# Conditional exact row-maximum pass (`row_max`) added before each of the two attention stages

A Trainium2 kernel in raw Bass, reviewed for correctness before it was run.

## The reference

~~~python
import numpy as np
import jax
import jax.numpy as jnp
def _softmax(x, axis=-1):
    return jax.nn.softmax(x, axis=axis)
def _gelu(x):
    return jax.nn.gelu(x, approximate=True)
def _silu(x):
    return jax.nn.silu(x)
def _sigmoid(x):
    return jax.nn.sigmoid(x)
def _layernorm(x, axis=-1, eps=1e-05):
    m = jnp.mean(x, axis=axis, keepdims=True)
    v = jnp.var(x, axis=axis, keepdims=True)
    return (x - m) / jnp.sqrt(v + eps)
def _scatter_add(tgt, idx, src, axis=0):
    return tgt.at[idx].add(src)
def _segment_sum(src, seg, n):
    return jax.ops.segment_sum(src, seg, n)
kernel_name = 'mk_seq_postln_d1_jaxref_r4_9c2f24'
def setup_inputs(seed: int=0):
    np.random.seed(seed)
    _w = jnp.asarray
    def _L0_attn_setup():
        import jax, jax.numpy as jnp
        import numpy as np
        D_MODEL = 256
        NUM_HEADS = 16
        BATCH = 2
        SEQ = 512
        def _trunc_normal(key, shape, std):
            return jax.random.truncated_normal(key, -3.0, 3.0, shape, dtype=jnp.float32) * std
        key = jax.random.key(seed)
        kx, kq, kk, kv, ko = jax.random.split(key, 5)
        std = (2.0 / (D_MODEL + D_MODEL)) ** 0.5
        return {'X': jax.random.normal(kx, (BATCH, SEQ, D_MODEL), dtype=jnp.float32), 'q_proj': _trunc_normal(kq, (D_MODEL, D_MODEL), std), 'k_proj': _trunc_normal(kk, (D_MODEL, D_MODEL), std), 'v_proj': _trunc_normal(kv, (D_MODEL, D_MODEL), std), 'o_proj': _trunc_normal(ko, (D_MODEL, D_MODEL), std)}
    _L0_attn_in = _L0_attn_setup()
    def _L0_ffn_setup():
        import jax, jax.numpy as jnp
        import numpy as np
        NUM_HEADS = 16
        TOP_K = 2
        key = jax.random.key(seed)
        ks = jax.random.split(key, 5)
        B, S, D, E = (4, 512, 256, 8)
        scale = 0.02
        return {'x': jax.random.normal(ks[0], (B, S, D), dtype=jnp.float32), 'W_qkv': jax.random.normal(ks[1], (D, 3 * D), dtype=jnp.float32) * scale, 'b_qkv': jnp.zeros((3 * D,), dtype=jnp.float32), 'W_gate': jax.random.normal(ks[2], (D, E), dtype=jnp.float32) * scale, 'b_gate': jnp.zeros((E,), dtype=jnp.float32), 'W_experts': jax.random.normal(ks[3], (E, D, D), dtype=jnp.float32) * scale, 'b_experts': jnp.zeros((E, D), dtype=jnp.float32)}
    _L0_ffn_in = _L0_ffn_setup()
    _d = {'L0_attn_X': _L0_attn_in['X'], 'L0_attn_q_proj': _L0_attn_in['q_proj'], 'L0_attn_k_proj': _L0_attn_in['k_proj'], 'L0_attn_v_proj': _L0_attn_in['v_proj'], 'L0_attn_o_proj': _L0_attn_in['o_proj'], 'L0_ffn_W_qkv': _L0_ffn_in['W_qkv'], 'L0_ffn_b_qkv': _L0_ffn_in['b_qkv'], 'L0_ffn_W_gate': _L0_ffn_in['W_gate'], 'L0_ffn_b_gate': _L0_ffn_in['b_gate'], 'L0_ffn_W_experts': _L0_ffn_in['W_experts'], 'L0_ffn_b_experts': _L0_ffn_in['b_experts']}
    _x0 = _d['L0_attn_X']
    _d['L0_attn_X'] = jax.random.normal(jax.random.fold_in(jax.random.key(seed), 1), (4, 2048, 256), dtype=_x0.dtype)
    del _x0
    return _d
def reference(L0_attn_X, L0_attn_q_proj, L0_attn_k_proj, L0_attn_v_proj, L0_attn_o_proj, L0_ffn_W_qkv, L0_ffn_b_qkv, L0_ffn_W_gate, L0_ffn_b_gate, L0_ffn_W_experts, L0_ffn_b_experts):
    def _L0_attn_ref(X, q_proj, k_proj, v_proj, o_proj):
        import jax, jax.numpy as jnp
        import numpy as np
        D_MODEL = 256
        NUM_HEADS = 16
        BATCH = 2
        SEQ = 512
        def _trunc_normal(key, shape, std):
            return jax.random.truncated_normal(key, -3.0, 3.0, shape, dtype=jnp.float32) * std
        B, S, D = X.shape
        H = NUM_HEADS
        d_k = D // H
        q_w = q_proj.reshape(H, d_k, D)
        k_w = k_proj.reshape(H, d_k, D)
        v_w = v_proj.reshape(H, d_k, D)
        o_w = o_proj.reshape(D, H, d_k).transpose(1, 0, 2)
        q = jnp.einsum('hkd,bsd->bhsk', q_w, X)
        k = jnp.einsum('hkd,bsd->bhsk', k_w, X)
        v = jnp.einsum('hkd,bsd->bhsk', v_w, X)
        scale = 1.0 / jnp.sqrt(jnp.asarray(d_k, dtype=X.dtype))
        scores = jnp.einsum('bhqk,bhsk->bhqs', q, k) * scale
        causal = jnp.tril(jnp.ones((S, S), dtype=bool))
        scores = jnp.where(causal, scores, jnp.asarray(-jnp.inf, dtype=scores.dtype))
        attn = jax.nn.softmax(scores, axis=-1)
        attn_out = jnp.einsum('bhqs,bhsk->bhqk', attn, v)
        return jnp.einsum('hdv,bhsv->bsd', o_w, attn_out)
    def _L0_ffn_ref(x, W_qkv, b_qkv, W_gate, b_gate, W_experts, b_experts):
        import jax, jax.numpy as jnp
        import numpy as np
        NUM_HEADS = 16
        TOP_K = 2
        B, S, D = x.shape
        H = NUM_HEADS
        hd = D // H
        E = W_gate.shape[-1]
        qkv = (x @ W_qkv + b_qkv).reshape(B, S, 3, H, hd)
        q, k, v = (qkv[:, :, 0], qkv[:, :, 1], qkv[:, :, 2])
        attn = jnp.einsum('bqhd,bkhd->bhqk', q, k) / jnp.sqrt(jnp.asarray(hd, x.dtype))
        attn = jax.nn.softmax(attn, axis=-1)
        attn_out = jnp.einsum('bhqk,bkhd->bqhd', attn, v).reshape(B, S, D)
        gate = jax.nn.softmax(x @ W_gate + b_gate, axis=-1)
        top_g, top_i = jax.lax.top_k(gate, TOP_K)
        combine = jnp.sum(jax.nn.one_hot(top_i, E, dtype=x.dtype) * top_g[..., None], axis=2)
        expert_out = jnp.einsum('bsd,edf->bsef', x, W_experts) + b_experts
        moe_out = jnp.einsum('bsef,bse->bsf', expert_out, combine)
        return attn_out + moe_out
    x = L0_attn_X
    x = _layernorm(x + _L0_attn_ref(x, L0_attn_q_proj, L0_attn_k_proj, L0_attn_v_proj, L0_attn_o_proj), axis=-1)
    x = _layernorm(x + _L0_ffn_ref(x, L0_ffn_W_qkv, L0_ffn_b_qkv, L0_ffn_W_gate, L0_ffn_b_gate, L0_ffn_W_experts, L0_ffn_b_experts), axis=-1)
    return x
_drawn_inputs = setup_inputs
def setup_inputs(seed=0):
    import zlib
    import numpy as np
    out = dict(_drawn_inputs(seed))
    spreads = {'L0_ffn_b_qkv': (0.0, 0.1), 'L0_ffn_b_gate': (0.0, 0.1), 'L0_ffn_b_experts': (0.0, 0.33)}
    factors = {'L0_ffn_W_qkv': 4.558}
    for name, (base, spread) in spreads.items():
        noise = np.random.default_rng([zlib.crc32(name.encode()), seed]).standard_normal(out[name].shape)
        drawn = base * np.exp(spread * noise) if base else spread * noise
        out[name] = jnp.asarray(drawn.astype(out[name].dtype))
    for name, factor in factors.items():
        out[name] = (out[name] * factor).astype(out[name].dtype)
    return out
~~~

## The kernel before

This version passed the check below.

Parts that the change does not touch are left out, as marked.

~~~python
from contextlib import ExitStack
import concourse.bass as bass
import numpy as np
from concourse import mybir
F32 = mybir.dt.float32
BF16 = mybir.dt.bfloat16
I32 = mybir.dt.int32
U32 = mybir.dt.uint32
ALU = mybir.AluOpType
ACT = mybir.ActivationFunctionType
AX = mybir.AxisListType
P = 128
B, S, D = 4, 2048, 256
H, E = 16, 8
DK = D // H
G = 4
NG = H // G
QT = 512
NT = S // QT
NKB = S // P
SUB = QT // P
C = D // P
HM = P // DK
PARTS = 3
ROWS = 6 * DK
VW = DK + 1
SCALE = DK ** -0.5
EPS = 1e-5
SHIFT_MAX = 30.0
MASK = -1e30
MARGIN = 1 + 1 / 64
NSC = 3
NPR = 6
N_BLOCKS = B * NT
def at(r, per, c):
    return (r + 1) * per + c
def before(u, n, ring):
# ... lines 38 to 40 left out
    return last + 1 - n
def alone(engine, k):
    engine.wait_ge(k.ident_loaded, 16)
def carry(k):
    k.carried += 1
    k.nc.vector.memset(k.unused[:, k.carried:k.carried + 1], 0.0)
class Build:
    def __init__(self, nc, ctx, args, out):
        self.nc, self.ctx, self.a, self.out = nc, ctx, args, out
        self.ps = ctx.enter_context(nc.psum_tensor("ps", [P, 8, QT], F32))
# ... lines 51 to 56 left out
        self.qs = nc.dram_tensor("q_parts", [B, H, PARTS * DK, S], BF16).ap()
        self.ks = nc.dram_tensor("k_parts", [B, H, PARTS * DK, S], BF16).ap()
        self.ms = nc.dram_tensor("minus_shift", [B, H, S], BF16).ap()
        self.vs = nc.dram_tensor("v_ones", [B, NG, NKB, P, G * VW], F32).ap()
    def sb(self, name, shape, dt, ctx=None):
        return (ctx or self.ctx).enter_context(self.nc.sbuf_tensor(name, shape, dt))
    def sem(self, name, ctx=None):
        return self.ctx.enter_context(self.nc.semaphore(name))
def start(k):
# ... lines 66 to 68 left out
    with nc.Block() as block:
        @block.sync
        def _(sp):
            sp.dma_start(k.ident[:, :], k.a["ident"]).then_inc(loaded, 16)
            sp.wait_ge(loaded, 16)
        @block.vector
        def _(dve):
# ... lines 76 to 78 left out
            nc.vector.memset(k.mhalf[:, :], -0.5).then_inc(zeroed, 1)
            nc.vector.memset(k.flag[:, :], 0).then_inc(zeroed, 1)
            dve.wait_ge(zeroed, 11)
class Projection:
    def __init__(self, k, ctx, layer):
        self.k, self.layer = k, layer
        sb = lambda name, shape, dt: k.sb(f"{name}{layer}", shape, dt, ctx)
# ... lines 86 to 154 left out
    def act_tiles(self, act, r, t):
        nc, ps = self.k.nc, self.k.ps
        for n in range(4):
# ... lines 158 to 162 left out
            act.wait_ge(self.stored_part[n], at(r, 48 * NT, 48 * t))
            nc.scalar.activation(self.part[:, n, 0, :], self.qf[:, n, :], ACT.Copy).then_inc(self.part_ready, 1)
            if n == 0:
                act.wait_ge(self.norm_ready, at(r, NT, t))
            nc.scalar.activation(self.sq[:, n, :], self.qf[:, n, :], ACT.Square).then_inc(self.sq_ready, 1)
    def act_v(self, act, r, t):
        nc, ps = self.k.nc, self.k.ps
        for b in range(2):
# ... lines 171 to 173 left out
            for s in range(2):
                last = nc.scalar.activation(self.v[:, 2 * b + s, :, 0:DK],
                                            ps[:, 4 + b, s * D:(s + 1) * D].rearrange("p (h e) -> p h e", e=DK), ACT.Copy)
            last.then_inc(self.v_copied, 1)
    def dve_v(self, dve, r, t, bias):
        nc, ps = self.k.nc, self.k.ps
        for b in range(2):
# ... lines 181 to 183 left out
            for s in range(2):
                last = nc.vector.tensor_tensor(self.v[:, 2 * b + s, :, 0:DK],
                                               ps[:, 4 + b, s * D:(s + 1) * D].rearrange("p (h e) -> p h e", e=DK),
                                               bias[:, :].rearrange("p (h e) -> p h e", e=DK), ALU.add)
            last.then_inc(self.v_copied, 1)
    def dve_split(self, dve, r, t):
        nc = self.k.nc
        for n in range(4):
            rest = self.rest[:, n % 2, :]
            step = lambda c: at(r, 12 * NT, 12 * t + 3 * n + c)
            dve.wait_ge(self.part_ready, at(r, 4 * NT, 4 * t + n + 1))
            dve.wait_ge(self.split, step(-3))
            nc.vector.tensor_tensor(rest, self.qf[:, n, :], self.part[:, n, 0, :], ALU.subtract).then_inc(self.split, 1)
            dve.wait_ge(self.split, step(1))
            nc.vector.tensor_copy(self.part[:, n, 1, :], rest).then_inc(self.split, 1)
            dve.wait_ge(self.split, step(2))
            nc.vector.tensor_tensor(self.part[:, n, 2, :], rest, self.part[:, n, 1, :], ALU.subtract).then_inc(self.split, 1)
    def dve_norms(self, dve, r, t):
        nc, ps = self.k.nc, self.k.ps
        dve.wait_ge(self.norm_ready, at(r, NT, t + 1))
        if t == 0:
            dve.wait_ge(self.shift_step, at(r, 3, 0))
        nc.vector.tensor_copy(self.qn[:, t * QT:(t + 1) * QT], ps[0:40, 7, :]).then_inc(self.norm_read, 1)
        nc.vector.tensor_reduce(self.kn[:, t:t + 1], ps[0:40, 6, :], AX.X, ALU.max).then_inc(self.norm_read, 1)
        if t == NT - 1:
            dve.wait_ge(self.norm_read, at(r, 2 * NT, 2 * NT))
            nc.vector.tensor_reduce(self.kmax[:, :], self.kn[:, :], AX.X, ALU.max).then_inc(self.shift_step, 1)
            dve.wait_ge(self.shift_step, at(r, 3, 1))
            dve.wait_ge(self.stored_shift, at(r, 32, 0))
            nc.vector.tensor_scalar(self.mshift[:, :], self.qn[:, :], -1.0, self.kmax[:, 0:1], ALU.mult,
                                    ALU.subtract).then_inc(self.shift_step, 1)
            dve.wait_ge(self.shift_step, at(r, 3, 2))
            nc.vector.tensor_reduce(self.least[:, bass.ds(r, 1)], self.mshift[:, :], AX.X, ALU.min).then_inc(self.shift_step, 1)
    def sp_store(self, sp, r, t):
        k = self.k
        for n in range(4):
            dst = (k.qs, k.ks)[n // 2]
            alone(sp, k)
            sp.wait_ge(self.split, at(r, 12 * NT, 12 * t + 3 * n + 3))
            for part in range(PARTS):
                to = dst[bass.ds(r, 1), HM * (n % 2):HM * (n % 2) + HM, part * DK:(part + 1) * DK, t * QT:(t + 1) * QT]
                sp.dma_start(to.rearrange("b h i s -> (b h) i s"), self.part[:, n, part, :]).then_inc(self.stored_part[n], 16)
        for s in range(SUB):
            alone(sp, k)
            sp.wait_ge(self.v_copied, at(r, 2 * NT, 2 * t + s // 2 + 1))
            to = k.vs[bass.ds(r, 1), :, t * SUB + s, :, :].rearrange("b g p e -> p (b g) e")
            sp.dma_start(to, self.v[:, s, :, :].rearrange("p (g j) e -> p g (j e)", g=NG)).then_inc(self.stored_v, 16)
        if t == NT - 1:
            alone(sp, k)
            sp.wait_ge(self.shift_step, at(r, 3, 2))
            for m in range(2):
                to = k.ms[bass.ds(r, 1), m * HM:(m + 1) * HM, :].rearrange("b h s -> (b h) s")
                sp.dma_start(to, self.mshift[32 * m:32 * m + HM, :]).then_inc(self.stored_shift, 16)
    def lead(self, engine, which):
        per = {"pe": ((self.qk_ready, 4 * NT), (self.v_ready, 2 * NT), (self.norm_ready, NT)),
               "act": ((self.qk_copied, 4 * NT), (self.part_ready, 4 * NT), (self.sq_ready, 4 * NT)),
               "dve": ((self.split, 12 * NT), (self.norm_read, 2 * NT), (self.shift_step, 3)),
               "sp": tuple((x, 48 * NT) for x in self.stored_part) + ((self.stored_v, 64 * NT), (self.stored_shift, 32))}
        for s, n in per[which]:
            engine.sem_inc(s, n)
    def sp_end(self, sp):
        for x in self.stored_part:
# ... lines 246 to 248 left out
        sp.wait_ge(self.shift_step, at(B - 1, 3, 3))
        gathered = self.gathered = self.k.sem(f"least_gathered_{self.layer}")
        with self.k.nc.allow_non_contiguous_dma(reason="one number per head and batch"):
            for m in range(2):
                sp.dma_start(self.least_row[0:1, m * B * HM:(m + 1) * B * HM],
                             self.least[32 * m:32 * m + HM, :]).then_inc(gathered, 16)
    def dve_flag(self, dve):
        nc = self.k.nc
        step = self.k.sem(f"flag_step_{self.layer}")
        dve.wait_ge(self.gathered, 32)
        nc.vector.tensor_reduce(self.least1[:, :], self.least_row[:, :], AX.X, ALU.min).then_inc(step, 1)
        dve.wait_ge(step, 1)
        nc.vector.tensor_scalar(self.k.flag[:, self.layer - 1:self.layer], self.least1[:, :], -SHIFT_MAX / SCALE, None,
                                ALU.is_lt).then_inc(step, 1)
        dve.wait_ge(step, 2)
def project(k):
    nc = k.nc
    with ExitStack() as ctx:
        pr = Projection(k, ctx, 1)
        xt = k.sb("xt", [P, 2, C, QT], F32, ctx)
        x_loaded = [k.sem(f"x_loaded{p}") for p in range(2)]
        half = NT // 2
        with nc.Block() as block:
            @block.sync
            def _(sp):
                pr.sp_consts(sp)
                pr.lead(sp, "sp")
                for s in x_loaded:
                    sp.sem_inc(s, 16 * half)
                with sp.Fori(0, B) as r:
                    for t in range(NT):
                        alone(sp, k)
                        sp.wait_ge(pr.v_ready, at(r, 2 * NT, 2 * (t - 1)))
                        src = k.a["xt"][bass.ds(r, 1), :, t * QT:(t + 1) * QT].rearrange("b (c p) s -> p (b c) s", p=P)
                        sp.dma_start(xt[:, t % 2, :, :], src).then_inc(x_loaded[t % 2], 16)
                        if t > 0:
                            pr.sp_store(sp, r, t - 1)
                    pr.sp_store(sp, r, NT - 1)
                pr.sp_end(sp)
            @block.tensor
            def _(pe):
                pr.lead(pe, "pe")
                pe.wait_ge(pr.consts, pr.n_consts)
                with pe.Fori(0, B) as r:
                    for t in range(NT):
                        pe.wait_ge(x_loaded[t % 2], at(r, 16 * half, 16 * (t // 2 + 1)))
                        pr.pe_tiles(pe, r, t, xt[:, t % 2, :, :])
                        pr.pe_v(pe, r, t, xt[:, t % 2, :, :])
                        pr.pe_norms(pe, r, t)
            @block.scalar
            def _(act):
                pr.lead(act, "act")
                act.sem_inc(pr.v_copied, 2 * NT)
                act.wait_ge(pr.set, 1)
                with act.Fori(0, B) as r:
                    for t in range(NT):
                        pr.act_tiles(act, r, t)
                        pr.act_v(act, r, t)
            @block.vector
            def _(dve):
                pr.lead(dve, "dve")
                nc.vector.memset(pr.v[:, :, :, DK:VW], 1.0).then_inc(pr.set, 1)
                with dve.Fori(0, B) as r:
                    for t in range(NT):
                        pr.dve_split(dve, r, t)
                        pr.dve_norms(dve, r, t)
                pr.dve_flag(dve)
def attend(k, layer):
    nc, ps = k.nc, k.ps
    causal = layer == 1
    quads = [(t, kb) for t in range(NT) for kb in range((t + 1) * SUB if causal else NKB)]
    NQ = len(quads)
    NH = 2 * NQ
    last_quad = [max(n for n, (t, _) in enumerate(quads) if t == u) for u in range(NT)]
    last_of_chunk = [max(n for n, (_, kb) in enumerate(quads) if kb // SUB == c) for c in range(NT)]
    R = B * NG
    off = lambda t, kb: max(0, kb - SUB * t) * P if causal else 0
    with ExitStack() as ctx:
        sb = lambda name, shape, dt: k.sb(f"{name}{layer}", shape, dt, ctx)
        sem = lambda name: k.sem(f"{name}_{layer}")
        qst = sb("q_stack", [ROWS + 1, G, S], BF16)
        kst = sb("k_stack", [ROWS + 1, G, S], BF16)
        vt = sb("v_keys", [P, NKB, G, VW], F32)
        prob = sb("prob", [P, NPR, 2, QT], F32)
        o_sb = sb("o_sb", [P, 2, QT], F32)
        rs = sb("rs", [P, 2, SUB, G], F32)
        o_n = sb("o_n", [P, 2, SUB, G, DK], F32)
        mask = sb("mask", [P, P], BF16)
        identb = sb("identb", [P, P], BF16)
        consts = sem("mask_loaded")
        ones_set = sem("k_ones_set")
        q_loaded = [sem(f"q_loaded{t}") for t in range(NT)]
        kv_loaded = [sem(f"kv_loaded{c}") for c in range(NT)]
        scores_ready = sem("scores_ready")
        probs_ready = sem("probs_ready")
        pv_done = sem("pv_done")
        o_copied = sem("o_copied")
        o_turned = sem("o_turned")
        o_read = sem("o_read")
        def load_q(sp, r, t):
            for row, n in ((0, 3), (3 * DK, 2), (5 * DK, 1)):
                src = qs_f[bass.ds(r * G, G), 0:n * DK, t * QT:(t + 1) * QT].rearrange("h i s -> i h s")
                sp.dma_start(qst[row:row + n * DK, :, t * QT:(t + 1) * QT], src).then_inc(q_loaded[t], 16)
            src = ms_f[bass.ds(r * G, G), t * QT:(t + 1) * QT].rearrange("(o h) s -> o h s", o=1)
            sp.dma_start(qst[ROWS:ROWS + 1, :, t * QT:(t + 1) * QT], src).then_inc(q_loaded[t], 16)
        def load_kv(sp, r, c):
            row = 0
            for part, n in ((0, 3), (1, 2), (2, 1)):
                for _ in range(n):
                    src = ks_f[bass.ds(r * G, G), part * DK:(part + 1) * DK, c * QT:(c + 1) * QT].rearrange("h i s -> i h s")
                    sp.dma_start(kst[row:row + DK, :, c * QT:(c + 1) * QT], src).then_inc(kv_loaded[c], 16)
                    row += DK
            src = vs_f[bass.ds(r, 1), c * SUB:(c + 1) * SUB, :, :].rearrange("b n p e -> p (b n) e")
            sp.dma_start(vt[:, c * SUB:(c + 1) * SUB, :, :].rearrange("p n j e -> p n (j e)"), src).then_inc(kv_loaded[c], 16)
        qs_f = k.qs.rearrange("b h i s -> (b h) i s")
        ks_f = k.ks.rearrange("b h i s -> (b h) i s")
        ms_f = k.ms.rearrange("b h s -> (b h) s")
        vs_f = k.vs.rearrange("b g n p e -> (b g) n p e")
        NQD, NKD = 4, 7
        OSTEPS = 3 if layer == 2 else 2
        with nc.Block() as block:
            @block.sync
            def _(sp):
                sp.dma_start(identb[:, :], k.a["identb"]).then_inc(consts, 16)
                sp.dma_start(mask[:, :], k.a["mask"]).then_inc(consts, 16)
                for s in q_loaded:
                    sp.sem_inc(s, 16 * NQD)
                for s in kv_loaded:
                    sp.sem_inc(s, 16 * NKD)
                with sp.Fori(0, R) as r:
                    for t in range(NT):
                        alone(sp, k)
                        sp.wait_ge(pv_done, at(r, NQ, last_quad[t] + 1 - NQ))
                        if t == NT - 1:
                            for c in range(NT):
                                alone(sp, k)
                                sp.wait_ge(pv_done, at(r, NQ, last_of_chunk[c] + 1 - NQ))
                                load_kv(sp, r, c)
                        load_q(sp, r, t)
            @block.tensor
            def _(pe):
                pe.sem_inc(scores_ready, NH)
                pe.sem_inc(pv_done, NQ)
                pe.sem_inc(o_turned, NT)
                pe.wait_ge(consts, 32)
                pe.wait_ge(ones_set, 1)
                def scores(r, n):
                    t, kb = quads[n]
                    w0 = off(t, kb)
                    if kb == 0:
                        pe.wait_ge(q_loaded[t], at(r, 16 * NQD, 16 * NQD))
                    if t == (kb // SUB if causal else 0) and kb % SUB == 0:
                        pe.wait_ge(kv_loaded[kb // SUB], at(r, 16 * NKD, 16 * NKD))
                    for half in range(2):
                        u = 2 * n + half
                        pe.wait_ge(probs_ready, at(r, NH, before(u, NH, NSC)))
                        for j in (2 * half, 2 * half + 1):
                            bank = 2 * (u % NSC) + j % 2
                            diagonal = causal and kb >= SUB * t
                            last = nc.tensor.matmul(ps[:, bank, w0:QT], kst[:, j, kb * P:(kb + 1) * P],
                                                    qst[:, j, t * QT + w0:(t + 1) * QT], start=True, stop=not diagonal)
                            if diagonal:
                                last = nc.tensor.matmul(ps[:, bank, w0:w0 + P], identb[:, :], mask[:, :],
                                                        start=False, stop=True)
                        last.then_inc(scores_ready, 1)
                def values(r, n):
# ... lines 415 to 419 left out
                    for j in range(G):
                        last = nc.tensor.matmul(ps[32 * j:32 * j + VW, 6 + t % 2, w0:QT], vt[:, kb, j, :],
                                                prob[:, (2 * n + j // 2) % NPR, j % 2, w0:QT],
                                                start=kb == 0, stop=n == last_quad[t])
                    last.then_inc(pv_done, 1)
                def turn(r, t):
                    pe.wait_ge(o_copied, at(r, NT, t + 1))
                    for s in range(SUB):
                        last = nc.tensor.transpose(ps[:, 6 + t % 2, s * P:(s + 1) * P], o_sb[:, t % 2, s * P:(s + 1) * P],
                                                   k.ident[:, :])
                    last.then_inc(o_turned, 1)
                with pe.Fori(0, R) as r:
                    scores(r, 0)
                    for n in range(NQ):
                        if n + 1 < NQ:
                            scores(r, n + 1)
                        values(r, n)
# ... lines 437 to 439 left out
                    turn(r, NT - 1)
            @block.scalar
            def _(act):
                act.sem_inc(probs_ready, NH)
                with act.Fori(0, R) as r:
                    for n, (t, kb) in enumerate(quads):
                        w0 = off(t, kb)
                        for half in range(2):
                            u = 2 * n + half
                            act.wait_ge(pv_done, at(r, NQ, (before(u, NH, NPR) + 1) // 2))
                            act.wait_ge(scores_ready, at(r, NH, u + 1))
                            sc = 2 * (u % NSC)
                            nc.scalar.activation(prob[:, u % NPR, :, w0:QT], ps[:, sc:sc + 2, w0:QT],
                                                 ACT.Exp, scale=SCALE).then_inc(probs_ready, 1)
            @block.vector
            def _(dve):
                nc.vector.memset(kst[ROWS:ROWS + 1, :, :], 1.0).then_inc(ones_set, 1)
                dve.sem_inc(o_copied, NT)
                dve.sem_inc(o_read, OSTEPS * NT)
                def normalise(r, b, g, t):
                    dve.wait_ge(o_turned, at(r, NT, t + 1))
                    o = ps[:, 6 + t % 2, :].rearrange("p (s j e) -> p s j e", s=SUB, j=G)
                    step = lambda c: at(r, OSTEPS * NT, OSTEPS * t + c)
                    nc.vector.reciprocal(rs[:, t % 2, :, :], o[:, :, :, DK]).then_inc(o_read, 1)
                    dve.wait_ge(o_read, step(1))
                    to = k.tok[:, bass.ds(b * NKB + t * SUB, SUB), bass.ds(g * G * DK, G * DK)]
                    dst = to.rearrange("p s (j e) -> p s j e", j=G) if layer == 1 else o_n[:, t % 2, :, :, :]
                    nc.vector.tensor_tensor(dst, o[:, :, :, 0:DK],
                                            rs[:, t % 2, :, :].unsqueeze(3).to_broadcast([P, SUB, G, DK]),
                                            ALU.mult).then_inc(o_read, 1)
                    if layer == 2:
                        dve.wait_ge(o_read, step(2))
                        nc.vector.tensor_tensor(to, o_n[:, t % 2, :, :, :].rearrange("p s j e -> p s (j e)"), to,
                                                ALU.add).then_inc(o_read, 1)
                with dve.Fori(0, B) as b:
                    with dve.Fori(0, NG) as g:
                        r = b * NG + g
                        for t in range(NT):
                            dve.wait_ge(pv_done, at(r, NQ, last_quad[t] + 1))
                            dve.wait_ge(o_turned, at(r, NT, t - 1))
                            nc.vector.tensor_copy(o_sb[:, t % 2, :], ps[:, 6 + t % 2, :]).then_inc(o_copied, 1)
                            normalise(r, b, g, t)
def middle(k):
    nc, ps = k.nc, k.ps
    a = k.a
    with ExitStack() as ctx:
# ... lines 486 to 534 left out
        GS = 12 + 2 * SUB
        NE = E // 2
        with nc.Block() as block:
            @block.sync
            def _(sp):
                pr.sp_consts(sp)
                for dst, src in ((wo[:, :, :], a["wo"].rearrange("(c p) n -> p c n", p=P)),
# ... lines 542 to 544 left out
                                 (iota[:, :], a["iota"])):
                    sp.dma_start(dst, src).then_inc(consts, 16)
                for c in range(C):
                    sp.dma_start(we[:, c, :].rearrange("p (e n) -> p e n", e=E),
# ... lines 549 to 554 left out
                with sp.Fori(0, B) as r:
                    for t in range(NT):
                        alone(sp, k)
                        sp.wait_ge(x1_ready, at(r, SUB * NT, SUB * (t - 1)))
                        src = a["x"][bass.ds(r, 1), t * QT:(t + 1) * QT, :].rearrange("b (s p) d -> p (b s) d", p=P)
                        sp.dma_start(xr[:, t % 2, :, :], src).then_inc(x_loaded[t % 2], 16)
                        if t > 0:
                            pr.sp_store(sp, r, t - 1)
# ... lines 563 to 565 left out
            def _(pool):
                pool.sem_inc(att_copied, NT)
                pool.sem_inc(rstd_ready, 2 * NT)
                def copy_att(r, t):
                    pool.wait_ge(att_turned, at(r, NT, t))
                    nc.gpsimd.tensor_copy(att[:, :, :], k.tok[:, bass.ds(r * NKB + t * SUB, SUB), :]).then_inc(att_copied, 1)
                with pool.Fori(0, B) as r:
                    copy_att(r, 0)
                    for t in range(NT):
                        if t + 1 < NT:
                            copy_att(r, t + 1)
                        pool.wait_ge(ln_step, at(r, 8 * NT, 8 * t + 8))
                        nc.gpsimd.tensor_tensor(rstd[:, 1, :], mv[:, :, 1], k.eps[:, :], ALU.add).then_inc(rstd_ready, 1)
                        pool.wait_ge(rstd_ready, at(r, 2 * NT, 2 * t + 1))
                        pool.wait_ge(x1_ready, at(r, SUB * NT, SUB * t))
                        nc.gpsimd.tensor_tensor(rstd[:, 0, :], rstd[:, 1, :], k.mhalf[:, :], ALU.pow).then_inc(rstd_ready, 1)
            @block.tensor
            def _(pe):
# ... lines 584 to 588 left out
                pe.wait_ge(consts, 16 * (5 + C + SUB))
                def turn(src, then):
                    for c in range(C):
                        for s in range(SUB):
# ... lines 593 to 669 left out
            def _(act):
# ... lines 671 to 673 left out
                act.wait_ge(pr.consts, pr.n_consts)
                def copy_turned(r, t, turned, dst, then):
                    act.wait_ge(turned, at(r, NT, t + 1))
                    for c in range(C):
                        nc.scalar.activation(dst[:, c, :], ps[:, 6 + c, :], ACT.Copy).then_inc(then, 1)
# ... lines 679 to 687 left out
                with act.Fori(0, B) as r:
                    copy_turned(r, 0, att_turned, att_t, att_t_copied)
                    project_block(r, 0)
                    for t in range(NT):
# ... lines 692 to 694 left out
                        if t + 1 < NT:
                            project_block(r, t + 1)
            @block.vector
            def _(dve):
                pr.lead(dve, "dve")
                for s, n in ((pr.v_copied, 2 * NT), (o_added, 2 * NT), (ln_step, 8 * NT), (x1_ready, SUB * NT),
                             (gate_step, GS * NT), (be_added, 2 * NT), (exp_added, SUB * E * NT)):
                    dve.sem_inc(s, n)
                nc.vector.memset(pr.v[:, :, :, DK:VW], 1.0).then_inc(pr.set, 1)
                dve.wait_ge(pr.set, 1)
                dve.wait_ge(consts, 16 * (5 + C + SUB))
                def layer_norm(r, t):
                    y = xr[:, t % 2, :, :]
                    dve.wait_ge(x_loaded[t % 2], at(r, 16 * half, 16 * (t // 2 + 1)))
                    for b in range(2):
                        dve.wait_ge(o_ready, at(r, 2 * NT, 2 * t + b + 1))
                        nc.vector.tensor_tensor(y[:, 2 * b:2 * b + 2, :], ps[:, 4 + b, :].rearrange("p (s d) -> p s d", s=2),
                                                y[:, 2 * b:2 * b + 2, :], ALU.add).then_inc(o_added, 1)
                    for s in range(SUB):
                        dve.wait_ge(o_added, at(r, 2 * NT, 2 * t + s // 2 + 1))
# ... lines 715 to 724 left out
                    for s in range(SUB):
                        nc.vector.tensor_scalar(x1[:, t % 2, s, :], y[:, s, :], mv[:, s, 0:1], rstd[:, 0, s:s + 1],
                                                ALU.subtract, ALU.mult).then_inc(x1_ready, 1)
                def gating(r, t):
                    count = [0]
                    def step(ins):
                        count[0] += 1
                        ins.then_inc(gate_step, 1)
                        dve.wait_ge(gate_step, at(r, GS * NT, GS * t + count[0]))
                    wide = lambda x: x.unsqueeze(2).to_broadcast([P, SUB, E])
                    dve.wait_ge(gate_ready, at(r, NT, t + 1))
                    step(nc.vector.tensor_tensor(logit[:, :, :], ps[:, 6, 0:SUB * E].rearrange("p (s e) -> p s e", s=SUB),
                                                 bg[:, :, :], ALU.add))
                    step(nc.vector.tensor_reduce(small[:, :, 0], logit[:, :, :], AX.X, ALU.max))
                    step(nc.vector.tensor_tensor(logit[:, :, :], logit[:, :, :], wide(small[:, :, 0]), ALU.subtract))
                    dve.wait_ge(exp_ready, at(r, NT, t + 1))
                    step(nc.vector.tensor_reduce(small[:, :, 1], expd[:, :, :], AX.X, ALU.add))
                    step(nc.vector.reciprocal(small[:, :, 2], small[:, :, 1]))
                    step(nc.vector.tensor_tensor(gate[:, :, :], expd[:, :, :], wide(small[:, :, 2]), ALU.mult))
                    for s in range(SUB):
                        carry(k)
                        step(nc.vector.max(top[:, s, :], gate[:, s, :]))
                    for s in range(SUB):
                        carry(k)
                        step(nc.vector.max_index(topi[:, s, :], top[:, s, :], gate[:, s, :]))
                    step(nc.vector.tensor_copy(topf[:, :, :], topi[:, :, :]))
                    io = iota[:, :].unsqueeze(1).to_broadcast([P, SUB, E])
                    step(nc.vector.tensor_tensor(hot[:, :, :], io, wide(topf[:, :, 0]), ALU.is_equal))
                    step(nc.vector.tensor_tensor(logit[:, :, :], io, wide(topf[:, :, 1]), ALU.is_equal))
                    step(nc.vector.tensor_tensor(hot[:, :, :], hot[:, :, :], logit[:, :, :], ALU.add))
                    step(nc.vector.tensor_tensor(comb[:, t % 2, :, :], hot[:, :, :], gate[:, :, :], ALU.mult))
                    nc.vector.tensor_copy(small[:, :, 3], small[:, :, 2]).then_inc(gate_step, 1)
                    assert count[0] + 1 == GS, count
                def add_experts(r, t):
                    acc = x1[:, t % 2, :, :]
                    for b in range(2):
                        dve.wait_ge(be_ready, at(r, 2 * NT, 2 * t + b + 1))
                        nc.vector.tensor_tensor(acc[:, 2 * b:2 * b + 2, :], ps[:, 4 + b, :].rearrange("p (s d) -> p s d", s=2),
                                                acc[:, 2 * b:2 * b + 2, :], ALU.add).then_inc(be_added, 1)
                    for s in range(SUB):
                        dve.wait_ge(be_added, at(r, 2 * NT, 2 * t + s // 2 + 1))
                        for e in range(E):
# ... lines 767 to 771 left out
                            if e == E - 1:
                                dst = k.tok[:, bass.ds(r * NKB + t * SUB + s, 1), :].rearrange("p o d -> p (o d)")
                            nc.vector.scalar_tensor_tensor(dst, ps[:, (n // 2) % 4, (n % 2) * D:(n % 2 + 1) * D],
                                                           comb[:, t % 2, s, e:e + 1], acc[:, s, :], ALU.mult,
                                                           ALU.add).then_inc(exp_added, 1)
                def project_block(r, t):
                    gating(r, t)
                    pr.dve_split(dve, r, t)
                    pr.dve_v(dve, r, t, bv)
                    pr.dve_norms(dve, r, t)
                with dve.Fori(0, B) as r:
                    layer_norm(r, 0)
                    project_block(r, 0)
# ... lines 785 to 791 left out
def norm_out(k):
    nc = k.nc
    with ExitStack() as ctx:
        stats = k.sb("stats_out", [P, SUB, 6], F32, ctx)
        mv = k.sb("mv_out", [P, SUB, 2], F32, ctx)
        var = k.sb("var_out", [P, SUB], F32, ctx)
        rstd = k.sb("rstd_out", [P, SUB], F32, ctx)
        ln_step = k.sem("out_ln_step")
        rstd_ready = k.sem("out_rstd_ready")
        normed = k.sem("out_normed")
        stored = k.sem("out_stored")
        with nc.Block() as block:
            @block.vector
            def _(dve):
                dve.sem_inc(ln_step, 8)
                dve.sem_inc(normed, SUB)
                with dve.Fori(0, N_BLOCKS) as r:
                    for s in range(SUB):
                        nc.vector.bn_stats(stats[:, s, :], k.tok[:, bass.ds(r * SUB + s, 1), :].rearrange("p o d -> p (o d)")).then_inc(ln_step, 1)
                    for s in range(SUB):
                        dve.wait_ge(ln_step, at(r, 8, s + 1))
                        carry(k)
                        nc.vector.bn_aggr(mv[:, s, :], stats[:, s, :]).then_inc(ln_step, 1)
                    dve.wait_ge(rstd_ready, at(r, 2, 2))
                    dve.wait_ge(ln_step, at(r, 8, 8))
                    for s in range(SUB):
                        row = k.tok[:, bass.ds(r * SUB + s, 1), :].rearrange("p o d -> p (o d)")
                        nc.vector.tensor_scalar(row, row, mv[:, s, 0:1], rstd[:, s:s + 1], ALU.subtract, ALU.mult).then_inc(normed, 1)
                    dve.wait_ge(normed, at(r, SUB, SUB))
            @block.gpsimd
            def _(pool):
                pool.sem_inc(rstd_ready, 2)
                with pool.Fori(0, N_BLOCKS) as r:
                    pool.wait_ge(ln_step, at(r, 8, 8))
                    nc.gpsimd.tensor_tensor(var[:, :], mv[:, :, 1], k.eps[:, :], ALU.add).then_inc(rstd_ready, 1)
                    pool.wait_ge(rstd_ready, at(r, 2, 1))
                    nc.gpsimd.tensor_tensor(rstd[:, :], var[:, :], k.mhalf[:, :], ALU.pow).then_inc(rstd_ready, 1)
            @block.sync
            def _(sp):
                out_f = k.out.rearrange("b (n p) d -> p (b n) d", p=P)
                with sp.Fori(0, N_BLOCKS) as r:
                    alone(sp, k)
                    sp.wait_ge(normed, at(r, SUB, SUB))
                    sp.dma_start(out_f[:, bass.ds(r * SUB, SUB), :], k.tok[:, bass.ds(r * SUB, SUB), :]).then_inc(stored, 16)
                sp.wait_ge(stored, 16 * N_BLOCKS)
def program(nc, args, out):
    with ExitStack() as ctx:
        k = Build(nc, ctx, args, out)
        start(k)
        project(k)
        attend(k, 1)
        middle(k)
        attend(k, 2)
        norm_out(k)
def kernel(L0_attn_X, L0_attn_q_proj, L0_attn_k_proj, L0_attn_v_proj, L0_attn_o_proj, L0_ffn_W_qkv, L0_ffn_b_qkv,
           L0_ffn_W_gate, L0_ffn_b_gate, L0_ffn_W_experts, L0_ffn_b_experts):
    import concourse.bacc as _bacc
    import ml_dtypes
    from concourse.bass_utils import run_bass_kernel_spmd as _run
    lay = np.ascontiguousarray
    x = np.asarray(L0_attn_X)
    head_of = np.arange(P)[:, None] // DK == np.arange(HM)[None, :]
    bf = ml_dtypes.bfloat16
    arrays = {
        "x": x,
        "xt": lay(np.swapaxes(x, 1, 2)),
        "wqk1": lay(np.concatenate([np.asarray(L0_attn_q_proj).T, np.asarray(L0_attn_k_proj).T], axis=1)),
        "wv1": lay(np.asarray(L0_attn_v_proj).T),
        "wo": lay(np.asarray(L0_attn_o_proj).T),
        "wqk2": lay(np.asarray(L0_ffn_W_qkv)[:, :2 * D]),
        "wv2": lay(np.asarray(L0_ffn_W_qkv)[:, 2 * D:]),
        "b_qkv": np.asarray(L0_ffn_b_qkv),
        "wg": np.asarray(L0_ffn_W_gate),
        "b_gate": np.asarray(L0_ffn_b_gate),
        "w_exp": np.asarray(L0_ffn_W_experts),
        "b_exp": np.asarray(L0_ffn_b_experts),
        "ident": np.eye(P, dtype=np.float32),
        "identb": np.eye(P, dtype=np.float32).astype(bf),
        "mask": np.where(np.arange(P)[:, None] > np.arange(P)[None, :], MASK, 0.0).astype(bf),
        "iota": np.tile(np.arange(E, dtype=np.float32), (P, 1)),
        "halves": (head_of * (0.5 * MARGIN)).astype(bf),
    }
    nc = _bacc.Bacc("TRN2", target_bir_lowering=False, num_devices=1)
    args = {n: nc.dram_tensor(f"in_{n}", v.shape, mybir.dt.from_np(v.dtype), kind="ExternalInput").ap()
            for n, v in arrays.items()}
    out = nc.dram_tensor("out_0", (B, S, D), F32, kind="ExternalOutput").ap()
    program(nc, args, out)
    r = _run(nc, [{f"in_{n}": v for n, v in arrays.items()}], core_ids=[0])
    return r.results[0]["out_0"]
~~~

## The change

The kernel shifts attention scores by an upper bound built from query and key norms, and `dve_flag` records whether that bound has become too large to be a good shift. The new stage reads the flag on the three engines it uses. When the flag is set, it recomputes the scores from the stored bf16 parts, takes each row's true maximum (with the causal mask in layer 1), and overwrites `minus_shift` in DRAM. When the flag is clear the stage is skipped and attention uses the bound as before.

~~~diff
--- before.py
+++ after.py
@@ -312,8 +312,111 @@
                     for t in range(NT):
                         pr.dve_split(dve, r, t)
                         pr.dve_norms(dve, r, t)
                 pr.dve_flag(dve)
+def row_max(k, layer):
+    nc, ps = k.nc, k.ps
+    causal = layer == 1
+    R = B * H
+    NQ = S // P
+    chunks = lambda n: n // SUB + 1 if causal else NT
+    with ExitStack() as ctx:
+        sb = lambda name, shape, dt: k.sb(f"max_{name}{layer}", shape, dt, ctx)
+        sem = lambda name: k.sem(f"max_{name}_{layer}")
+        qst = sb("q", [ROWS, S], BF16)
+        kst = sb("k", [ROWS, S], BF16)
+        mask = sb("mask", [P, SUB, QT], F32)
+        masked = sb("masked", [P, 2, QT], F32)
+        part = sb("part", [P, NQ, NT], F32)
+        biggest = sb("biggest", [P, NQ], F32)
+        row = sb("row", [NQ, P], BF16)
+        loaded, masks = sem("loaded"), sem("mask_loaded")
+        cleared = sem("cleared")
+        ready = sem("ready")
+        read = sem("read")
+        step = sem("step")
+        turned = sem("turned")
+        stored = sem("stored")
+        on_mask = sem("on_mask")
+        ND = 9
+        qs_f = k.qs.rearrange("b h i s -> (b h) i s")
+        ks_f = k.ks.rearrange("b h i s -> (b h) i s")
+        ms_f = k.ms.rearrange("b h (n p) -> (b h) n p", p=P)
+        def taken(engine):
+            return engine.value_load(k.flag[0:1, layer - 1:layer], min_val=0, max_val=1)
+        with nc.Block() as block:
+            @block.sync
+            def _(sp):
+                with sp.If(taken(sp) > 0):
+                    sp.dma_start(mask[:, :, :], k.a["mask_wide"]).then_inc(masks, 16)
+                    sp.sem_inc(loaded, 16 * ND)
+                    sp.sem_inc(stored, 16)
+                    with sp.Fori(0, R) as r:
+                        alone(sp, k)
+                        sp.wait_ge(read, at(r, NQ, 0))
+                        at_row = 0
+                        for n in (3, 2, 1):
+                            src = qs_f[bass.ds(r, 1), 0:n * DK, :].rearrange("h i s -> (h i) s")
+                            sp.dma_start(qst[at_row:at_row + n * DK, :], src).then_inc(loaded, 16)
+                            part_k = 3 - n
+                            for _ in range(n):
+                                src = ks_f[bass.ds(r, 1), part_k * DK:(part_k + 1) * DK, :].rearrange("h i s -> (h i) s")
+                                sp.dma_start(kst[at_row:at_row + DK, :], src).then_inc(loaded, 16)
+                                at_row += DK
+                        alone(sp, k)
+                        sp.wait_ge(step, at(r, 2, 2))
+                        sp.dma_start(ms_f[bass.ds(r, 1), :, :].rearrange("h n p -> (h n) p"), row[:, :]).then_inc(stored, 16)
+                    sp.wait_ge(stored, 16 * (R + 1))
+            @block.tensor
+            def _(pe):
+                with pe.If(taken(pe) > 0):
+                    pe.sem_inc(ready, NQ)
+                    pe.sem_inc(turned, 1)
+                    with pe.Fori(0, R) as r:
+                        pe.wait_ge(loaded, at(r, 16 * ND, 16 * ND))
+                        for n in range(NQ):
+                            pe.wait_ge(read, at(r, NQ, n - 1))
+                            if n == 0:
+                                pe.wait_ge(step, at(r, 2, 0))
+                            for c in range(chunks(n)):
+                                last = nc.tensor.matmul(ps[:, 4 * (n % 2) + c, :], qst[:, n * P:(n + 1) * P],
+                                                        kst[:, c * QT:(c + 1) * QT], start=True, stop=True)
+                            last.then_inc(ready, 1)
+                        pe.wait_ge(step, at(r, 2, 1))
+                        nc.tensor.transpose(ps[0:NQ, 0, 0:P], biggest[:, :], k.ident[:, :]).then_inc(turned, 1)
+            @block.vector
+            def _(dve):
+                with dve.If(taken(dve) > 0):
+                    nc.vector.memset(part[:, :, :], -3e38).then_inc(cleared, 1)
+                    dve.sem_inc(read, NQ)
+                    dve.sem_inc(step, 2)
+                    dve.sem_inc(on_mask, NQ)
+                    dve.wait_ge(cleared, 1)
+                    dve.wait_ge(masks, 16)
+                    with dve.Fori(0, R) as r:
+                        for n in range(NQ):
+                            full = chunks(n) - (1 if causal else 0)
+                            dve.wait_ge(ready, at(r, NQ, n + 1))
+                            if n == 0:
+                                dve.wait_ge(step, at(r, 2, 0))
+                            bank = 4 * (n % 2)
+                            if causal:
+                                dve.wait_ge(read, at(r, NQ, n - 1))
+                                nc.vector.tensor_tensor(masked[:, n % 2, :], ps[:, bank + full, :], mask[:, n % SUB, :],
+                                                        ALU.add).then_inc(on_mask, 1)
+                            if full:
+                                last = nc.vector.tensor_reduce(part[:, n, 0:full], ps[:, bank:bank + full, :], AX.X, ALU.max)
+                            if causal:
+                                dve.wait_ge(on_mask, at(r, NQ, n + 1))
+                                last = nc.vector.tensor_reduce(part[:, n, full:full + 1], masked[:, n % 2, :], AX.X, ALU.max)
+                            last.then_inc(read, 1)
+                        dve.wait_ge(read, at(r, NQ, NQ))
+                        dve.wait_ge(turned, at(r, 1, 0))
+                        nc.vector.tensor_reduce(biggest[:, :], part[:, :, :], AX.X, ALU.max).then_inc(step, 1)
+                        dve.wait_ge(turned, at(r, 1, 1))
+                        dve.wait_ge(stored, at(r, 16, 0))
+                        nc.vector.tensor_scalar(row[:, :], ps[0:NQ, 0, 0:P], -1.0, None, ALU.mult).then_inc(step, 1)
+                    dve.wait_ge(step, at(R - 1, 2, 2))
 def attend(k, layer):
     nc, ps = k.nc, k.ps
     causal = layer == 1
     quads = [(t, kb) for t in range(NT) for kb in range((t + 1) * SUB if causal else NKB)]
@@ -838,10 +941,12 @@
     with ExitStack() as ctx:
         k = Build(nc, ctx, args, out)
         start(k)
         project(k)
+        row_max(k, 1)
         attend(k, 1)
         middle(k)
+        row_max(k, 2)
         attend(k, 2)
         norm_out(k)
 def kernel(L0_attn_X, L0_attn_q_proj, L0_attn_k_proj, L0_attn_v_proj, L0_attn_o_proj, L0_ffn_W_qkv, L0_ffn_b_qkv,
            L0_ffn_W_gate, L0_ffn_b_gate, L0_ffn_W_experts, L0_ffn_b_experts):
@@ -867,8 +972,10 @@
         "b_exp": np.asarray(L0_ffn_b_experts),
         "ident": np.eye(P, dtype=np.float32),
         "identb": np.eye(P, dtype=np.float32).astype(bf),
         "mask": np.where(np.arange(P)[:, None] > np.arange(P)[None, :], MASK, 0.0).astype(bf),
+        "mask_wide": np.where(np.arange(QT)[None, None, :] > np.arange(P)[:, None, None] + P * np.arange(SUB)[None, :, None],
+                              MASK, 0.0).astype(np.float32),
         "iota": np.tile(np.arange(E, dtype=np.float32), (P, 1)),
         "halves": (head_of * (0.5 * MARGIN)).astype(bf),
     }
     nc = _bacc.Bacc("TRN2", target_bir_lowering=False, num_devices=1)
~~~

## The check

The check is the build for the chip, then a run in the instruction-level simulator with its race detector on. The run must end, and the outputs must be finite and agree with the reference within bounds. The ways it can end:

A. it passes
B. a data race: two accesses to the same memory (SBUF, PSUM or DRAM) that nothing orders, a PSUM bank conflict among them
C. a semaphore race: a wait that different increments can meet, or an increment or clear that is not ordered with a wait and can change what the wait sees
D. deadlock or hang: instructions wait on each other for ever, whether the build finds the cycle, the simulator stops, or the run times out
E. NaN or inf turns up in an output or on the way
F. wrong values: finite, but they differ from the reference by more than the check allows
G. a read of memory that was never written or still holds another tile's data, or an access out of bounds
H. the build refuses the kernel: no space, an operand or instruction that the hardware rules do not allow, or a check of the builder such as low-precision accumulation
I. the chip stops the program with an error

## The review, before the run

**Branch.** SP, PE and DVE each run `value_load(k.flag[0:1, layer - 1:layer], ...)` and branch on it. DVE writes the flag in `dve_flag`, which ends with `dve.wait_ge(step, 2)`. The block boundary then orders that write before all three loads. All three read the same word, so they branch alike. Every lead increment sits inside the branch, so a skipped stage leaves no half-counted semaphore. The dtype of `k.flag` is not shown; `I32` is imported and the bounds 0..1 fit an integer flag.

**Is the branch taken?** The threshold is 30/0.25 = 120 on 0.5·(|q|²+max|k|²)·MARGIN. Layer 1 has about unit variance per element, giving roughly 50 to 55. Layer 2 has variance 256·(0.02·4.558)² ≈ 2.13, giving roughly 105 to 115. That is close, so the body must be right as well.

**Loads.** Per trip there are 3 q and 6 k DMAs, so `ND = 9`. `at_row` runs 0..48, 48..80, 80..96, filling all 96 rows. The pairs are q0q1q2·k0, q0q1·k1 and q0·k2, as in `attend`. PE waits `at(r, 144, 144)`, the full sum, and SP starts the next trip only at `read >= 16(r+1)`. So `qst` and `kst` are never overwritten under a matmul.

**PSUM.** Tile `n` uses banks `4 * (n % 2) + c`, and PE waits `read >= 16(r+1) + n - 1`, so tile n-2 has been drained. The transpose into bank 0 follows `step` at(r,2,1), which DVE raises only after all 16 reads. The next trip's first matmul waits `step` at(r,2,0), after `row` was read out of bank 0. DVE and PE therefore never share a bank. In the causal branch the unmarked first reduce is covered by `last.then_inc(read, 1)` on the later one, the same in-order pattern as `dve_v`.

**DVE buffers.**
- `masked` is double-buffered; its reuse waits for n-2, and its read waits `on_mask`.
- `part` is preset to -3e38 behind `cleared`, so the causal entries never computed are defined. Its reuse waits `step` at(r,2,0).
- `biggest` is rewritten only after `turned` at(r,1,0).
- `row` is rewritten only after `stored` at(r,16,0).

**Counts over 64 trips.**
- `read`: 16 lead + 16 per trip.
- `step`: 2 + 2.
- `turned`: 1 + 1.
- `on_mask`: 16 lead + 16 per trip, the per-trip part causal only, and waited on only there.
- `stored`: 16 + 16, and the final wait 16·65 = 1040 is exact.
- `loaded`: tops out at 65·144 = 9360, higher than the 2176 of `scores_ready` in `attend`. Nothing shown sets a limit below that.

**Progress.** SP issues the mask load before its loop, and DVE gives its leads before waiting `masks`. Within a trip the chain is load, matmuls, reduces, transpose, negate, store, with no cycle.

**DRAM.** The `minus_shift` store is waited for by SP before the block ends, ahead of `attend`'s loads. The earlier bound store belongs to the previous block, whose `sp_end` drains stores.

**Shapes and rules.** `mask_wide` is [128, 4, 512] and masks key > p + 128·(n%4) in chunk n//4, which is causal. The transpose takes [128,16] fp32 to [16,128]. DVE takes at most one PSUM tensor input per instruction; the Trainium skill's PSUM page sets that limit. GpSimd and DMA never touch PSUM. The stage's own buffers take about 20 KiB per partition and are freed before `attend`. There are 18 new semaphores on an estimated 100 or so, below the 256 on the core in the Trainium skill's architecture overview, of which some are reserved.

**Numerics.** Rounding -max to bf16 leaves a small residual that cancels in the normalisation, since the same stored shift is applied to every key of a row. If the branch is skipped, results equal the earlier passing version.

**Least trusted place.** The engine-level `If` on a loaded value, with a `Fori` inside it, on SP, PE and DVE. It is the only construct here without precedent in the visible code, so any failure would most likely be at build or in the race checker's view of it.

Chances: A 86%, B 2%, C 2%, D 2%, E 1%, F 2%, G 1%, H 3%, I 1%.

Forecast: A.

## The result

The version passed the check.

## Which parts matter

Each of these was run through the same check:

- the change without its part at lines 842 to 844 (from `attend(k, 1)`) of the kernel before: passed the check

## Why

**What the run with a part left out decides.** Lines 842 to 844 of the kernel before are `attend(k, 1)`, `middle(k)` and `attend(k, 2)`. The part there is the two calls `row_max(k, 1)` and `row_max(k, 2)`. Without them the function is defined but never called, and the check still passes. On the checked inputs the norm bound alone is therefore a good enough shift. The whole change passes as well, so the calls neither refuse to build nor spoil the result.

Nothing printed says whether `taken(...) > 0` held in either layer. By the estimate in the review, layer 1 is far below 120 and layer 2 is close to it. If both flags were 0, the run exercised the loads of the flag and the branches, and the loop bodies were built without being executed. The points below show from code why the body holds when it does run.

**Bank 0.** The transpose writes `ps[0:NQ, 0, 0:P]`, which tile 14 used before and tile 0 of the next trip uses after.
- Before: PE waits `step` at(r, 2, 1), which DVE raises only after `dve.wait_ge(read, at(r, NQ, NQ))`, so all 16 tiles are drained.
- After: `if n == 0: pe.wait_ge(step, at(r, 2, 0))` needs 2(r+1), which includes the increment of the instruction that reads bank 0 into `row`.
- That second wait is a direct guard, but the order also holds through SP: SP waits for `step` at(r, 2, 2) before it issues the next trip's loads, and PE waits for all of those loads on `loaded` before its first matmul.

**Other tiles.** Tiles alternate between banks 0 to 3 and 4 to 7. `pe.wait_ge(read, at(r, NQ, n - 1))` needs 16(r+1) + n - 1, so tile n-2 has been read. With `n - 2` in its place, PE could overwrite that half while DVE reduces it (not run).

**Unwritten entries of `part`.** In layer 1 tile n fills only `n // SUB + 1` of four chunk slots, yet `biggest` reduces all four. `memset(part[:, :, :], -3e38)` and the wait on `cleared` make the rest defined and too small to win. Without the memset, that reduce would read entries that nothing in the stage wrote (not run).

**Counts.** The leads match the per-trip sums: 16 and 16 for `read`, 2 and 2 for `step`, 1 and 1 for `turned`, 16 and 16 for `stored`, 144 and 144 for `loaded`. Suppose DVE's `sem_inc(read, NQ)` were missing and the branch taken. SP's wait in the loop for 16 on `read` stands ahead of the q and k loads. PE's wait on `loaded` stands ahead of its matmuls, and DVE's wait on `ready` stands ahead of its reduces. SP would wait for DVE, DVE for PE and PE for SP (not run).

**Row buffer and DRAM.** `row` is rewritten only after `stored` at(r, 16, 0), and SP ends the branch on `16 * (R + 1)` = 1040. The new shifts have landed before `attend` loads them.

**Values.** `k.ms` viewed as `(b h) n p` matches `row` as [tile, query in tile]. The rounded shift is common to all keys of a query, so it cancels in the normalisation.

## On a chip

If the flags were 0, the simulator pass says nothing about the loop bodies on a chip, and nothing shown tells which way the branches went. When the bodies run, a missed order on a bank would be costly: the Trainium skill's PSUM page says that two engines on one bank and quadrant at once raise an error and can give wrong data. In layer 1, for tiles with full chunks, the first reduce into `part` carries no increment of its own and rests on the later one, as the first instruction of each pair in `dve_v` does; how the chip treats this was not run.

## The review in hindsight

The forecast was right. The useful step was to treat the body as if it might be taken ("That is close, so the body must be right as well") and then to count most of its semaphores; `ready` is not in its list. The bank 0 argument names both the wait before the transpose and the wait after it, but does not say that SP's wait on `step` before the next loads already covers the second.

The review's remark that a skipped branch gives the earlier passing version's results fits the run without the two calls, which also passes, though that run contains no branch. That run further shows that taking the branch was not needed for correct values on these inputs.

One small weakness: the review lists the DVE waits on `step` at(r, 2, 0) and `turned` at(r, 1, 0) as the guards of `part` and `biggest`. DVE has already waited for `turned` at(r, 1, 1) in the trip before, which is the same value, r + 2, as at(r + 1, 1, 0). That earlier wait also implies that the reduce out of `part` is finished. The stated guards are sufficient but not what the order hangs on.

The place it trusted least, the engine-level `If` around a `Fori`, built and ran; whether the inner loops executed is not shown.

## What to carry to other kernels

When a change adds a stage behind a run-time flag, check the body as if it always runs, because a passing check may have skipped it. A run without the stage that also passes shows only that the checked inputs do not need it. Count each lead against its per-trip sum, and follow a bank that serves two purposes in a trip, here score tile and transpose output, across the loop's back edge. Where a reduction covers slots that some trips never fill, look for the line that gives them a neutral value.
